# A change to a kernel

A Trainium2 kernel in Tile. Each change is traced through the code before it is run; then its result is given, and at the end why.

## The inputs

The reference program's inputs, by name, type and shape:

~~~text
x: float32 [3125, 256]
src: int32 [103125]
dst: int32 [103125]
edge_attr_64: float32 [103125, 64]
L0_gnn_W_message: float32 [320, 256]
L0_gnn_mlp_W0: float32 [256, 256]
L0_gnn_mlp_b0: float32 [256]
L0_gnn_mlp_W1: float32 [256, 256]
L0_gnn_mlp_b1: float32 [256]
L0_gnn_mlp_W2: float32 [256, 256]
L0_gnn_mlp_b2: float32 [256]
L0_gnn_ln_aggr_scale: float32 [256]
L0_gnn_ln_aggr_bias: float32 [256]
L0_gnn_ln_out_scale: float32 [256]
L0_gnn_ln_out_bias: float32 [256]
L0_mix_Wq: float32 [4, 256, 256]
L0_mix_Wk: float32 [4, 256, 256]
L0_mix_Wv: float32 [4, 256, 256]
L0_mix_Wo: float32 [4, 256, 256]
L0_mix_bo: float32 [4, 256]
L0_mix_ln1_g: float32 [4, 256]
L0_mix_ln1_b: float32 [4, 256]
L0_mix_W1: float32 [4, 256, 1024]
L0_mix_b1: float32 [4, 1024]
L0_mix_W2: float32 [4, 1024, 256]
L0_mix_b2: float32 [4, 256]
L0_mix_ln2_g: float32 [4, 256]
L0_mix_ln2_b: float32 [4, 256]
L0_ffn_W_gat: float32 [256, 16]
L0_ffn_att_src: float32 [4, 4]
L0_ffn_att_dst: float32 [4, 4]
L0_ffn_b_gat: float32 [16]
L0_ffn_ln_gamma: float32 [16]
L0_ffn_ln_beta: float32 [16]
L0_ffn_W1: float32 [4, 256, 512]
L0_ffn_b1: float32 [4, 512]
L0_ffn_W2: float32 [4, 512, 256]
L0_ffn_b2: float32 [4, 256]
L0_ffn_edge_index: int32 [2, 65536]
~~~

## The kernel

This version passes the check below. Parts that the changes do not touch are left out, as marked.

~~~python
from contextlib import ExitStack
import concourse.bass as bass
import concourse.tile as tile
from concourse import mybir
from concourse.masks import make_identity
from concourse._compat import with_exitstack
F32 = mybir.dt.float32
BF16 = mybir.dt.bfloat16
I32 = mybir.dt.int32
F16 = mybir.dt.float16
AF = mybir.ActivationFunctionType
ALU = mybir.AluOpType
AX = mybir.AxisListType
PSUM = bass.MemoryType.PSUM
DRAM = bass.MemoryType.DRAM
P = 128
N = 3125
NT = 25
NP = NT * P
LAST = N - (NT - 1) * P
D = 256
DE = 64
DM = D + DE
E = 103125
KB = 4
EB = KB * P
TM = -(-E // P)
EP = TM * P
# ... lines 29 to 37 left out
TE = E2 // P
NEXP = 4
GC = 8
SRC = 4096
# ... lines 42 to 47 left out
PAIRS = [list(range(c, min(c + 2, NT))) for c in range(0, NT, 2)]
CHUNKS = [list(range(c, min(c + 4, NT))) for c in range(0, NT, 4)]
@with_exitstack
def kernel_body(ctx: ExitStack, tc: tile.TileContext, a: dict, out: bass.AP):
    nc = tc.nc
    ctx.enter_context(nc.allow_non_contiguous_dma(reason="short vectors by partition"))
    V, S, G, T = nc.vector, nc.scalar, nc.gpsimd, nc.tensor
    const = ctx.enter_context(tc.tile_pool(name="const", bufs=1))
    state = ctx.enter_context(tc.tile_pool(name="state", bufs=1))
    small = ctx.enter_context(tc.tile_pool(name="small", bufs=4))
    dram = ctx.enter_context(tc.tile_pool(name="dram", bufs=1, space=DRAM))
# ... lines 59 to 66 left out
    before = const.tile([P, P], F32, name="before")
    G.affine_select(out=before, in_=ones, pattern=[[1, P]], compare_op=ALU.is_gt, fill=0.0,
                    base=0, channel_multiplier=-1)
    after = const.tile([P, P], F32, name="after")
    G.affine_select(out=after, in_=ones, pattern=[[-1, P]], compare_op=ALU.is_gt, fill=0.0,
# ... lines 72 to 83 left out
    G.iota(spare, pattern=[[0, 1]], base=N, channel_multiplier=1, allow_small_or_imprecise_dtypes=True)
    ids = const.tile([P, P], F32, name="ids")
    G.iota(ids, pattern=[[1, P]], base=0, channel_multiplier=0, allow_small_or_imprecise_dtypes=True)
    zero = const.tile([P, DM], F32, name="zero")
# ... lines 88 to 165 left out
    run_d = dram.tile([EP + NP, DM], F32, name="run_d")
    nc.sync.dma_start(run_d[EP:, :].rearrange("(p k) c -> p k c", p=P),
                      zero.rearrange("p (o c) -> p o c", o=1).to_broadcast([P, NT, DM]))
    dst_p = a["dst"][:EP].rearrange("(p t) -> p t", t=TM)
    src_i = mi.tile([P, TM], I32, name="src_i")
    nc.sync.dma_start(src_i, a["src"][:EP].rearrange("(p t) -> p t", t=TM))
    dst_f = mi.tile([P, TM], F32, name="dst_f")
    dx = ExitStack()
    dstx = dx.enter_context(tc.tile_pool(name="dx", bufs=1)).tile([P, TM + 1], I32, name="dstx")
    V.memset(dstx[:, 0:1], -1)
    nc.sync.dma_start(dstx[:, 1:], dst_p)
    nc.sync.dma_start(dstx[1:P, 0:1], dst_p[0:P - 1, TM - 1:TM])
# ... lines 178 to 180 left out
    stay = mi.tile([P, TM], BF16, name="stay")
    falls = small.tile([P, 1], F32, name="falls")
    V.tensor_tensor(stay, dstx[:, 1:], dstx[:, :TM], op=ALU.is_lt)
    V.tensor_reduce(falls, stay, AX.X, ALU.max)
    V.tensor_tensor(stay, dstx[:, 1:], dstx[:, :TM], op=ALU.is_equal)
    V.tensor_copy(dst_f, dstx[:, 1:])
    lastd = state.tile([P, 1], F32, name="lastd")
    V.tensor_copy(lastd, dstx[:, TM:])
# ... lines 189 to 191 left out
    G.iota(never, pattern=[[0, 1]], base=0, channel_multiplier=1, allow_small_or_imprecise_dtypes=True)
# ... lines 193 to 195 left out
    V.tensor_tensor(cont, dstx[:, TM:], nxt, op=ALU.is_equal)
    dx.close()
    ps = pg.tile([P, DM], F32, name="ps_g")
# ... lines 199 to 203 left out
    V.tensor_tensor(cont, cont, in_order, op=ALU.mult)
    uns_i = state.tile([P, 1], I32, name="uns_i")
    V.tensor_copy(uns_i, unsorted)
    def message_batch(gb, acc, b):
# ... lines 208 to 215 left out
        m = gb.tile([P, KB, DM], F32, name="g_m", bufs=2)
# ... lines 217 to 224 left out
        for t in range(KB):
            G.indirect_dma_start(out=m[:, t, :D], out_offset=None, in_=xn_d,
                                 in_offset=bass.IndirectOffsetOnAxis(ap=si[:, t:t + 1], axis=0))
# ... lines 228 to 236 left out
        V.tensor_tensor(away, away, n_seen, op=ALU.mult)
        to = gb.tile([P, KB], I32, name="g_to", bufs=3)
        V.tensor_tensor(to, di, away, op=ALU.add)
        for t in range(KB):
            ps = pg.tile([P, DM], F32, name="ps_g")
            T.matmul(ps, same[:, t, :], m[:, t, :], start=True, stop=True)
            o = gb.tile([P, DM], F32, name="g_o", bufs=6)
            S.copy(o, ps)
            G.indirect_dma_start(out=acc[(b * KB + t) % NACC],
                                 out_offset=bass.IndirectOffsetOnAxis(ap=to[:, t:t + 1], axis=0),
                                 in_=o, in_offset=None, compute_op=ALU.add)
    flag = nc.values_load(uns_i[0:1, 0:1], min_val=0, max_val=1)
    with tc.If(flag > 0):
        acc = [dram.tile([AR, DM], F32, name=f"acc{r}") for r in range(NACC)]
        for r in range(NACC):
            nc.sync.dma_start(acc[r].rearrange("(p k) c -> p k c", p=P),
                              zero.rearrange("p (o c) -> p o c", o=1).to_broadcast([P, AR // P, DM]))
        with tc.tile_pool(name="gb", bufs=2) as gb:
            for b in range(NB):
                message_batch(gb, acc, b)
            for t in range(NT):
                part = []
                for r in range(NACC):
                    m = gb.tile([P, DM], F32, name="g_part", tag="g_o", bufs=6)
# ... lines 261 to 264 left out
                nc.sync.dma_start(run_d[EP + t * P:EP + (t + 1) * P, :], part[0])
# ... lines 266 to 269 left out
    with tc.tile_pool(name="tmp", bufs=1) as tmp:
# ... lines 271 to 274 left out
        V.tensor_single_scalar(d, e, 5, op=ALU.logical_shift_right)
# ... lines 276 to 279 left out
        V.scalar_tensor_tensor(pairs0, e, float(SRC), e_src, op0=ALU.mult, op1=ALU.add)
    bins = const.tile([P, P, GC], F16, name="bins")
    G.iota(bins, pattern=[[1, P], [0, GC]], base=0, channel_multiplier=0, allow_small_or_imprecise_dtypes=True)
    bin_p = const.tile([P, 1], F32, name="bin_p")
    G.iota(bin_p, pattern=[[0, 1]], base=0, channel_multiplier=1, allow_small_or_imprecise_dtypes=True)
# ... lines 285 to 295 left out
    sum_i = state.tile([P, NT], I32, name="sum_i")
# ... lines 297 to 302 left out
    def ends_begin():
        offs = etile("offs")
        G.iota(node_n, pattern=[[P, NT]], base=0, channel_multiplier=1, allow_small_or_imprecise_dtypes=True)
        G.iota(offs, pattern=[[P, NT]], base=0, channel_multiplier=0, allow_small_or_imprecise_dtypes=True)
        V.tensor_scalar(last_t, offs, -1.0, lastd, op0=ALU.mult, op1=ALU.add)
        V.tensor_scalar(prev_t, offs, -1.0, prevd, op0=ALU.mult, op1=ALU.add)
        V.tensor_scalar(whole_t, last_t, never, None, op0=ALU.max)
        V.tensor_scalar(above, node_n, 0.5, None, op0=ALU.add)
    def ends_tile(t):
        le = mw.tile([P, P], F32, name="le", tag="hn", bufs=5)
        V.tensor_scalar(le, ids, whole_t[:, t:t + 1], None, op0=ALU.is_ge)
        T.matmul(whole_ps[:, t:t + 1], le, ones[:, :1], start=True, stop=True, skip_group_check=True)
        own = mw.tile([P, P], F32, name="own_p", tag="hn", bufs=5)
        V.scalar_tensor_tensor(own, ids, prev_t[:, t:t + 1], le, op0=ALU.is_ge, op1=ALU.subtract)
        for k, (c0, c1) in enumerate(((0, TM // 2), (TM // 2, TM))):
            ps = pa.tile([P, 512], F32, name="ps_a")
            T.matmul(ps[:, :c1 - c0], own, dst_f[:, c0:c1], start=True, stop=True)
            hit = mw.tile([P, TM // 2], BF16, name="d_hit", tag="hn", bufs=5)
            V.tensor_scalar(hit, ps[:, :c1 - c0], above[:, t:t + 1], None, op0=ALU.is_lt, op1=ALU.add,
                            accum_out=cnt2n[:, k, t:t + 1])
    def ends_done():
        cnt = etile("cnt_n")
        V.tensor_tensor(cnt, cnt2n[:, 0, :], cnt2n[:, 1, :], op=ALU.add)
        V.scalar_tensor_tensor(cnt, whole_ps, float(TM), cnt, op0=ALU.mult, op1=ALU.add)
        cnt_d = dram.tile([1 + NP, 1], F32, name="cnt_d")
        nc.sync.dma_start(cnt_d[0:1, :], zero[0:1, 0:1])
        nc.sync.dma_start(cnt_d[1:, :].rearrange("(c p) o -> p (c o)", p=P), cnt)
        own_n = etile("own_n")
        nc.sync.dma_start(own_n, cnt_d[:NP, :].rearrange("(c p) o -> p (c o)", p=P))
        V.tensor_tensor(has_m, cnt, own_n, op=ALU.is_gt)
        V.tensor_scalar(has_m, has_m, unsorted, None, op0=ALU.max)
        V.tensor_scalar(cnt, cnt, -1.0, 0.0, op0=ALU.add, op1=ALU.max)
        V.tensor_scalar(node_n, node_n, float(EP), None, op0=ALU.add)
        V.tensor_tensor(node_n, node_n, cnt, op=ALU.subtract)
        V.scalar_tensor_tensor(cnt, node_n, unsorted, cnt, op0=ALU.mult, op1=ALU.add)
        V.tensor_copy(sum_i, cnt)
    msgs = ExitStack()
    mg = msgs.enter_context(tc.tile_pool(name="mg", bufs=1))
    last_m = state.tile([P, DM], F32, name="last_m")
    attr = a["edge_attr_64"]
    def attributes(m, t0, k):
        full, rest = divmod(E, TM)
        cols = min(max(rest - t0, 0), k)
        if cols == k:
            ap = attr[t0:t0 + 1, :]
            src = bass.AP(ap.tensor, ap.offset, [[TM * DE, full + 1], [DE, k], [1, DE]])
            nc.sync.dma_start(m[:full + 1, :k, D:], src)
            return
        V.memset(m[:, :k, D:], 0.0)
        src = attr[:full * TM, :].rearrange("(p t) d -> p t d", t=TM)[:, t0:t0 + k, :]
        for p0, p1 in ((0, 112), (112, full)):
            nc.sync.dma_start(m[p0:p1, :k, D:], src[p0:p1])
        if cols:
            nc.sync.dma_start(m[full:full + 1, :cols, D:],
                              attr[full * TM + t0:full * TM + t0 + cols, :].rearrange("(o t) d -> o t d", o=1))
    later = mybir.DependencyInfo(mybir.DependencyClass.NoSync, mybir.DependencyReason.SCHED_ONLY)
    STARTS = list(range(0, TM, KM))
    chunks = []
    def gather_chunk():
        t0 = STARTS[len(chunks)]
        k = min(KM, TM - t0)
        m = mg.tile([P, KM, DM], F32, name="m_run", bufs=3)
        attributes(m, t0, k)
        for t in range(k):
            last_gather[0] = G.indirect_dma_start(
                out=m[:, t, :D], out_offset=None, in_=xn_d,
                in_offset=bass.IndirectOffsetOnAxis(ap=src_i[:, t0 + t:t0 + t + 1], axis=0))
        chunks.append(m)
    def sum_up(c, pinned):
        j, t = divmod(c, KM)
        m = chunks[j]
        k = min(KM, TM - STARTS[j])
        if c:
            before_m = m[:, t - 1, :] if t else chunks[j - 1][:, KM - 1, :]
            add = V.scalar_tensor_tensor(m[:, t, :], before_m, stay[:, c:c + 1], m[:, t, :],
                                         op0=ALU.mult, op1=ALU.add)
            if pinned:
                tc.keep_in_program_order(add)
        if t == k - 1:
            nc.sync.dma_start(run_d[:EP, :].rearrange("(p t) c -> p t c", t=TM)[:, STARTS[j]:STARTS[j] + k, :], m[:, :k, :])
            if c == TM - 1:
                V.tensor_copy(last_m, m[:, t, :])
        if j and t == 0 and len(chunks) < len(STARTS):
            gather_chunk()
    last_gather = [None]
    for _ in range(3):
# ... lines 389 to 396 stand in the diff
            pinned = False
            clock["columns"] += 1
            if clock["columns"] == TM:
                for _ in range(len(jobs) - N_JOBS + ENDS):
                    jobs.pop(0)[1]()
# ... lines 402 to 408 stand in the diff
        mi_open.close()
        pw = early.enter_context(tc.tile_pool(name="pw", bufs=1))
        wk2 = early.enter_context(tc.tile_pool(name="wk2", bufs=1))
        wm = pw.tile([P, 3, D], F32, name="wm")
        nc.sync.dma_start(wm[:, 0:2, :], a["L0_gnn_W_message"][0:D, :].rearrange("(c p) n -> p c n", p=P))
        nc.sync.dma_start(wm[:DE, 2, :], a["L0_gnn_W_message"][D:DM, :])
        gw = [weight(pw, a[f"L0_gnn_mlp_W{i}"], 2, D, f"gw{i}") for i in range(3)]
        gbias = [by_column(pw, a[f"L0_gnn_mlp_b{i}"], 2, f"gbias{i}") for i in range(3)]
        ga = by_column(pw, a["L0_gnn_ln_aggr_scale"], 2, "ga")
        gab = by_column(pw, a["L0_gnn_ln_aggr_bias"], 2, "gab")
        go = by_row(pw, a["L0_gnn_ln_out_scale"], D, "go")
# ... lines 420 to 429 stand in the diff
            k, n0, w = len(c), c[0] * P, len(c) * P
            for i, t in enumerate(c):
                goes_on = wk2.tile([P, P], F32, name="goes_on")
                V.tensor_scalar(goes_on, ids, last_t[:, t:t + 1], cont, op0=ALU.is_equal, op1=ALU.mult)
# ... lines 434 to 439 stand in the diff
            cmv = small.tile([P, 4, 2], F32, name="cmv")
            for i, t in enumerate(c):
                ps = pt.tile([P, 512], F32, name="ps_t")
# ... lines 443 to 466 stand in the diff
                        T.matmul(ps[:, :w], gw[i][:, kc, m * P:(m + 1) * P], h[:, kc, :w], start=kc == 0, stop=kc == 1)
                    S.activation(h2[:, m, :w], ps[:, :w], AF.Relu if i < 2 else AF.Identity, bias=gbias[i][:, m:m + 1])
# ... lines 469 to 474 stand in the diff
                for m in range(2):
# ... lines 476 to 482 stand in the diff
            else:
                V.memset(xin, 0.0)
                nc.sync.dma_start(xin[:LAST, 0, :], a["x"][n0:N, :])
            for i, t in enumerate(c):
                normed(h0[:, i, :], h0[:, i, :], r, i)
                V.tensor_tensor(h0[:, i, :], h0[:, i, :], go, op=ALU.mult)
# ... lines 489 to 497 stand in the diff
    cum2 = so.tile([P, LO], F32, name="cum2")
    clock["placed"] = 0
    def one_hot(t, dig, n, name, bufs):
        o = so.tile([P, n, GC], F16, name=name, bufs=bufs)
        V.tensor_tensor(o, bins[:, :n, :], dig[:, t:t + GC].rearrange("p (o t) -> p o t", o=1).to_broadcast([P, n, GC]),
                        op=ALU.is_equal)
        return o
    def one_hots(t):
        return one_hot(t, hi, P, "oh_hi", 2), one_hot(t, lo, LO, "oh_lo", 3)
    def count_group(t):
        ohh, ohl = one_hots(t)
        for i in range(GC):
            T.matmul(table, ohh[:, :, i], ohl[:, :, i], start=t + i == 0, stop=t + i == TE - 1, skip_group_check=True)
    def starts():
        cnt2 = so.tile([P, LO], F32, name="cnt2")
        V.tensor_copy(cnt2, table)
        V.tensor_tensor_scan(cum2, ones[:, :LO], cnt2, 0.0, op0=ALU.mult, op1=ALU.add)
        ps = pg.tile([P, LO], F32, name="ps_g")
        T.matmul(ps[:, :1], before, cum2[:, LO - 1:], start=True, stop=True)
        V.tensor_tensor(cum2, cum2, cnt2, op=ALU.subtract)
        base2 = so.tile([P, 1], F32, name="base2")
        V.tensor_copy(base2, ps[:, :1])
        V.tensor_scalar(cum2, cum2, base2, None, op0=ALU.add)
        nc.sync.dma_start(start_d, cum2)
    def place_group(t):
        late = looks.pop() if looks else None
        if t < TE:
            hr = so.tile([P, P, GC], F16, name="hr", bufs=2)
            nc.sync.dma_start(hr.rearrange("p e t -> p (e t)"),
                              row_h[t // GC].rearrange("(o e) t -> o (e t)", o=1).to_broadcast([P, P * GC]))
            ohT = so.tile([P, P, GC], F16, name="ohT", bufs=2)
            V.tensor_scalar(ohT, hr, bin_p, None, op0=ALU.is_equal)
            ohh, ohl = one_hots(t)
            if t == 0:
                T.matmul(table, ident, cum2, start=True, stop=False, skip_group_check=True)
            near = so.tile([P, LO], F16, name="near", bufs=2)
            S.activation(near, table, AF.Identity, bias=half)
            rest = so.tile([P, LO], F16, name="rest", bufs=2)
            V.scalar_tensor_tensor(rest, table, half, near, op0=ALU.add, op1=ALU.subtract)
            cnt = pg.tile([P, LO, GC - 1], F32, name="ps_g")
            for i in range(GC):
                if i < GC - 1:
                    T.matmul(cnt[:, :, i], ohh[:, :, i], ohl[:, :, i], start=True, stop=True)
                T.matmul(table, ohh[:, :, i], ohl[:, :, i], start=False, stop=t + i == TE - 1, skip_group_check=True)
            run = so.tile([P, LO, GC - 1], F16, name="run", bufs=2)
            V.tensor_tensor_scan(run.rearrange("p l i -> p (l i)"), goes.rearrange("p l i -> p (l i)"),
                                 cnt.rearrange("p l i -> p (l i)"), 0.0, op0=ALU.mult, op1=ALU.add)
            earlier = so.tile([P, GC, P], F16, name="earlier", bufs=2)
            for i0 in range(0, GC, 4):
                ps = pt.tile([P, 4, P], F32, name="ps_t")
                for i in range(4):
                    T.matmul(ps[:, i, :], ident_h, mask, start=True, stop=False)
                    T.matmul(ps[:, i, :], ohT[:, :, i0 + i], ohT[:, :, i0 + i], start=False, stop=True)
                S.activation(earlier[:, i0:i0 + 4, :], ps, AF.Relu)
            looks.append((t, ohT, ohl, near, rest, run, earlier))
        if late:
            t, ohT, ohl, near, rest, run, earlier = late
            look = pg.tile([P, GC, LO], F32, name="ps_g")
            for i in range(GC):
                T.matmul(look[:, i, :], ohT[:, :, i], near, start=True, stop=False)
                T.matmul(look[:, i, :], ohT[:, :, i], rest, start=False, stop=False)
                if i:
                    T.matmul(look[:, i, :], ohT[:, :, i], run[:, :, i - 1], start=False, stop=False)
                T.matmul(look[:, i, :], earlier[:, i, :], ohl[:, :, i], start=False, stop=True)
            own = so.tile([P, GC, LO], F32, name="own_bin", bufs=1)
            V.scalar_tensor_tensor(own, look, E2 / 2, ohl.rearrange("p l i -> p i l"), op0=ALU.add, op1=ALU.mult)
            with nc.allow_low_precision(reason="sums of integers below 2**24"):
                V.tensor_reduce(place[:, t:t + GC], own, AX.X, ALU.add)
            clock["placed"] = t + GC
    looks = []
    def send(t):
        with tc.issue_after(last_gather[0].ins):
            i = G.indirect_dma_start(out=by_dst, out_offset=bass.IndirectOffsetOnAxis(ap=place[:, t:t + 1], axis=0),
                                     in_=pairs0[:, t:t + 1], in_offset=None)
        tc.declare_no_dep(i.ins, group="by_dst", reason="each place is written once")
        tc.add_to_no_dep_group("by_dst", i.ins)
    jobs = [(1.5, lambda t=t: count_group(t)) for t in range(0, TE, GC)]
    jobs += [(3.0, starts), (1.0, lambda: edge_ranges())]
    jobs += [(1.0, ends_begin)] + [(2.3, lambda t=t: ends_tile(t)) for t in range(NT)] + [(3.0, ends_done)]
    ENDS = len(jobs)
    jobs += [(4.5, lambda t=t: place_group(t)) for t in range(0, TE + GC, GC)]
    N_JOBS = len(jobs)
    spare_us = [0.0]
    def beside(us):
        spare_us[0] = min(spare_us[0] + us, 20.0)
        while jobs and jobs[0][0] <= spare_us[0]:
            job_us, job = jobs.pop(0)
            spare_us[0] -= job_us
            job()
            pace(job_us)
    QS = DH ** (-0.25)
    groups = {}
    def next_hT(c, g, b):
        first = c[0] // 8 * 8 if c[0] < 24 else 16
        if c[0] == first:
            last = first + 7 if first < 16 else NT - 1
            groups[first] = rstd_of(mv[:, first:last + 1, :], eps5)
        r = groups[first]
        hn = []
        for i, t in enumerate(c):
            h = mw.tile([P, D], F32, name="hn", bufs=5)
            normed(h, xm[:, t, :], r, t - first)
            hn.append(h)
        transposed(hT[:, :, c[0] * P:(c[-1] + 1) * P], hn, g, b)
    def finish(c):
        k, n0, w = len(c), c[0] * P, len(c) * P
        cmv = small.tile([P, 4, 2], F32, name="cmv")
        for i0 in range(0, k, 2):
            ts = c[i0:i0 + 2]
            gx = mw.tile([P, 2, D], F32, name="gx", tag="qT", bufs=4)
            nc.sync.dma_start(gx[:, :len(ts), :], gx_d[ts[0] * P:(ts[-1] + 1) * P, :].rearrange("(c p) d -> p c d", p=P))
            V.tensor_tensor(xm[:, ts[0]:ts[-1] + 1, :], gx[:, :len(ts), :], xm[:, ts[0]:ts[-1] + 1, :], op=ALU.add)
        for i, t in enumerate(c):
            stats(xm[:, t, :], cmv[:, i, :])
        r = rstd_of(cmv[:, :k, :], eps5)
        z = []
        for i, t in enumerate(c):
            h = mw.tile([P, D], F32, name="hn", bufs=5)
            normed(h, xm[:, t, :], r, i)
            z.append(h)
        transposed(hT[:, :, n0:n0 + w], z)
        for t in c:
            ps = pg.tile([P, HG], F32, name="ps_g")
            for kc in range(2):
                T.matmul(ps, hT[:, kc, t * P:(t + 1) * P], wg[:, kc, :], start=kc == 0, stop=kc == 1)
            V.tensor_copy(tab[:, t, :HG], ps)
        for i in range(2):
            prod = small.tile([P, 4, HG], F32, name="prod", bufs=2)
            V.tensor_tensor(prod[:, :k, :], tab[:, c[0]:c[-1] + 1, :HG],
                            att[i].rearrange("p (o f) -> p o f", o=1).to_broadcast([P, k, HG]), op=ALU.mult)
            V.tensor_reduce(tab[:, c[0]:c[-1] + 1, HG + H4 * i:HG + H4 * (i + 1)],
                            prod[:, :k, :].rearrange("p t (h e) -> p t h e", h=H4), AX.X, ALU.add)
        nc.sync.dma_start(tab_d[n0:n0 + w, :].rearrange("(c p) f -> p c f", p=P), tab[:, c[0]:c[-1] + 1, :])
        for t in c:
            i = G.indirect_dma_start(out=tgt_d, out_offset=bass.IndirectOffsetOnAxis(ap=start_i[:, t:t + 1], axis=0),
                                     in_=tab[:, t, HG + H4:], in_offset=None)
            tc.declare_no_dep(i.ins, group="tgt", reason="each place is written once")
            tc.add_to_no_dep_group("tgt", i.ins)
    wg = weight(state, a["L0_ffn_W_gat"], 2, HG, "wg")
    att = [by_row(state, a[nm].rearrange("h e -> (h e)"), HG, nm[-7:])
           for nm in ("L0_ffn_att_src", "L0_ffn_att_dst")]
    has = state.tile([P, NT], F32, name="has")
    end_i = state.tile([P, NT], I32, name="end_i")
    start_i = state.tile([P, NT], I32, name="start_i")
    away = state.tile([P, NT], F32, name="away_n")
    G.iota(away, pattern=[[P, NT]], base=E2, channel_multiplier=1, allow_small_or_imprecise_dtypes=True)
    tgt_d = dram.tile([E2 + NP, H4], F32, name="tgt_d")
    nc.sync.dma_start(tgt_d[:E2, :].rearrange("(p a b) h -> p a (b h)", p=P, b=DE),
                      zero[:, :DE * H4].rearrange("p (o h) -> p o h", o=1).to_broadcast([P, TE // DE, DE * H4]))
    def edge_ranges():
        start = small.tile([P, NT], F32, name="start", bufs=1)
        end = small.tile([P, NT], F32, name="end", bufs=1)
        start_f = start_d.rearrange("a b -> (a b)")
        nc.sync.dma_start(start, start_f[0:NP].rearrange("(c p) -> p c", p=P))
        nc.sync.dma_start(end, start_f[1:NP + 1].rearrange("(c p) -> p c", p=P))
        V.tensor_tensor(has, end, start, op=ALU.is_gt)
        V.tensor_scalar(end_i, end, -1.0, 0.0, op0=ALU.add, op1=ALU.max)
        V.tensor_tensor(start, start, away, op=ALU.subtract)
        V.tensor_tensor(start, start, has, op=ALU.mult)
        V.tensor_tensor(start_i, start, away, op=ALU.add)
    edges = {}
# ... lines 659 to 672 stand in the diff
        reset = so.tile([P, TE], F32, name="reset", tag="hr", bufs=2)
        V.tensor_scalar(reset, keep, -1.0, BIG, op0=ALU.add, op1=ALU.mult)
        si = so.tile([P, TE], I32, name="si", tag="oh_hi", bufs=2)
        src = so.tile([P, TE], I32, name="src", tag="earlier", bufs=2)
        V.tensor_single_scalar(src, srt, SRC - 1, op=ALU.bitwise_and)
        V.tensor_scalar(si, src, float(N - 1), None, op0=ALU.min)
        whole = state.tile([P, 1], F32, name="whole")
        V.tensor_reduce(whole, keep, AX.X, ALU.min)
        whole_r = state.tile([P, 1], F32, name="whole_r")
        V.tensor_scalar(whole_r, whole, -1.0, BIG, op0=ALU.add, op1=ALU.mult)
        d0 = state.tile([P, 1], I32, name="d0")
        ends_f = small.tile([P, 2], F32, name="ends_f", bufs=1)
        V.tensor_copy(ends_f[:, 0:1], tgt[:, 0:1])
        V.tensor_copy(ends_f[:, 1:2], tgt[:, TE - 1:])
        V.tensor_scalar(d0, ends_f[:, 0:1], float(N - 1), None, op0=ALU.min)
        ends_in = state.tile([P, 1], F32, name="ends_in")
        out_f = small.tile([P, 1], F32, name="out_f", bufs=1)
        V.tensor_copy(out_f, bound[:, 1:2])
        V.tensor_tensor(out_f, out_f, ends_f[:, 1:2], op=ALU.is_equal)
        V.tensor_tensor(ends_in, ends_f[:, 0:1], ends_f[:, 1:2], op=ALU.is_equal)
        V.tensor_tensor(ends_in, ends_in, out_f, op=ALU.mult)
        V.tensor_scalar(ends_in, ends_in, -1.0, 1.0, op0=ALU.mult, op1=ALU.add)
        V.tensor_tensor(ends_in, ends_in, keep[:, 0:1], op=ALU.mult)
        first_t = state.tile([P, NT], F32, name="first_t")
        G.iota(first_t, pattern=[[P, NT]], base=0, channel_multiplier=0, allow_small_or_imprecise_dtypes=True)
        V.tensor_scalar(first_t, first_t, -1.0, ends_f[:, 0:1], op0=ALU.mult, op1=ALU.add)
        edges.update(keep=keep, reset=reset, si=si, whole=whole, whole_r=whole_r, d0=d0, ends_in=ends_in, first_t=first_t)
    for t in range(NT):
        stats(xm[:, t, :], mv[:, t, :])
    for l in range(DEPTH):
        g1 = by_column(mx, a["L0_mix_ln1_g"][l], 2, "g1")
        b1n = by_column(mx, a["L0_mix_ln1_b"][l], 2, "b1n")
        wk = weight(mx, a["L0_mix_Wk"][l], 2, D, "wk")
        wv = weight(mx, a["L0_mix_Wv"][l], 2, D, "wv")
        wq = weight(mx, a["L0_mix_Wq"][l], 2, D, "wq")
        wo = weight(mx, a["L0_mix_Wo"][l], 2, D, "wo")
        bo = by_row(mx, a["L0_mix_bo"][l], D, "bo")
        V.tensor_scalar_mul(bo, bo, 1.0 / HEADS)
        g2 = by_column(mx, a["L0_mix_ln2_g"][l], 2, "g2")
        b2n = by_column(mx, a["L0_mix_ln2_b"][l], 2, "b2n")
        w1 = weight(mx, a["L0_mix_W1"][l], 2, FF, "w1")
        b1 = by_column(mx, a["L0_mix_b1"][l], FF // P, "b1")
        w2 = weight(mx, a["L0_mix_W2"][l], FF // P, D, "w2")
        b2s = bias_rows(mx, a["L0_mix_b2"][l], "b2")
        kT = mx.tile([P, 2, NP], F32, name="kT", tag="kg")
        V.memset(kT[:, :, N:], 0.0)
        kmaxs = small.tile([P, 2, len(CHUNKS)], F32, name="kmaxs", bufs=2)
        for c in CHUNKS:
            next_hT(c, g1, b1n)
            n0, n1 = c[0] * P, min((c[-1] + 1) * P, N)
            for m in range(2):
                ps = pa.tile([P, 512], F32, name="ps_a")
                for kc in range(2):
                    T.matmul(ps[:, :n1 - n0], wk[:, kc, m * P:(m + 1) * P], hT[:, kc, n0:n1],
                             start=kc == 0, stop=kc == 1)
                V.tensor_reduce(kmaxs[:, m, c[0] // 4:c[0] // 4 + 1], ps[:, :n1 - n0], AX.X, ALU.max)
                S.copy(kT[:, m, n0:n1], ps[:, :n1 - n0])
            pace(5.5 * len(c) / 4)
            beside(3.0)
        kmax = small.tile([P, 2], F32, name="kmax")
        V.tensor_reduce(kmax, kmaxs, AX.X, ALU.max)
        V.tensor_scalar_mul(kmax, kmax, -QS)
        ksum = small.tile([P, 2], F32, name="ksum")
        for m in range(2):
            S.activation(kT[:, m, :N], kT[:, m, :N], AF.Exp, bias=kmax[:, m:m + 1], scale=QS,
                         accum_out=ksum[:, m:m + 1])
        V.reciprocal(ksum, ksum)
        def query(c):
            k, w = len(c), len(c) * P
            ps = pa.tile([P, 2, D], F32, name="ps_a")
# ... lines 743 to 748 stand in the diff
            qm = small.tile([P, 2 * HEADS, 1], F32, name="qm")
            V.tensor_reduce(qm[:, :nh, :], ps_q, AX.X, ALU.max)
            V.tensor_tensor(q[:, :nh, :], ps_q, qm[:, :nh, :].to_broadcast([P, nh, DH]), op=ALU.subtract)
            S.activation(q[:, :nh, :], q[:, :nh, :], AF.Exp, scale=QS)
            qs = small.tile([P, 2 * HEADS, 1], F32, name="qs")
            V.tensor_reduce(qs[:, :nh, :], q[:, :nh, :], AX.X, ALU.add)
            V.reciprocal(qs[:, :nh, :], qs[:, :nh, :])
            V.tensor_tensor(q[:, :nh, :], q[:, :nh, :], qs[:, :nh, :].to_broadcast([P, nh, DH]), op=ALU.mult)
            qT = mw.tile([P, 2, 2 * P], F32, name="qT", tag="qT", bufs=4)
            ps = pt.tile([P, 512], F32, name="ps_t")
            qf = q.rearrange("p h d -> p (h d)")
            for m in range(2):
# ... lines 761 to 766 stand in the diff
        ctxT = pg.tile([P, 2, P], F32, name="ps_g")
        for t in range(NT):
            ps = pa.tile([P, 512], F32, name="ps_a")
            for kc in range(2):
                T.matmul(ps[:, :D], hT[:, kc, t * P:(t + 1) * P], wv[:, kc, :], start=kc == 0, stop=kc == 1)
            for m in range(2):
                T.transpose(ps[:, D + m * P:D + (m + 1) * P], kT[:, m, t * P:(t + 1) * P], ident)
            vk = mw.tile([P, 2, D], F32, name="vk", bufs=2)
            S.copy(vk.rearrange("p a d -> p (a d)"), ps)
            for m in range(2):
                T.matmul(ctxT[:, m, :], vk[:, 0, m * P:(m + 1) * P], vk[:, 1, m * P:(m + 1) * P],
                         start=t == 0 and m == 0, stop=t == NT - 1, skip_group_check=True)
            pace(1.6)
            if t % 2:
                beside(3.0)
        cT = mw.tile([P, 2, P], F32, name="cT", bufs=1)
        for m in range(2):
            V.tensor_tensor(cT[:, m, :], ctxT[:, m, :], blocks, op=ALU.mult)
        ps = pa.tile([P, 2, D], F32, name="ps_a")
        for m in range(2):
            T.matmul(ps[:, m, :], cT[:, m, :], wo[:, m, :], start=True, stop=True)
        co = mw.tile([P, 2, D], F32, name="co", bufs=1)
        for m in range(2):
            V.scalar_tensor_tensor(co[:, m, :], ps[:, m, :], ksum[:, m:m + 1], bo, op0=ALU.mult, op1=ALU.add)
        for j, c in enumerate(PAIRS):
            k, qT = len(c), ahead[j]
            if j + AHEAD < len(PAIRS):
                ahead.append(query(PAIRS[j + AHEAD]))
            ps = pa.tile([P, 2, D], F32, name="ps_a")
# ... lines 796 to 806 stand in the diff
            n0, n1 = c[0] * P, (c[-1] + 1) * P
            gT = []
            for f in range(FF // P):
                ps = pa.tile([P, 512], F32, name="ps_a")
                for kc in range(2):
                    T.matmul(ps[:, :n1 - n0], w1[:, kc, f * P:(f + 1) * P], hT[:, kc, n0:n1],
                             start=kc == 0, stop=kc == 1)
                gf = gT_all[:, (c[0] // 4 * (FF // P) + f) % 12, :]
                S.activation(gf[:, :n1 - n0], ps[:, :n1 - n0], AF.Gelu, bias=b1[:, f:f + 1])
                gT.append(gf)
                pace(1.75 * len(c) / 4)
            for i0 in range(0, len(c), 2):
                ts = c[i0:i0 + 2]
                k = len(ts)
                ps = pa.tile([P, 2, D], F32, name="ps_a")
                T.matmul(ps[:, :k, :], ones_b, b2s[:, :k, :], start=True, stop=False, skip_group_check=True)
                for i in range(k):
                    for f in range(FF // P):
                        T.matmul(ps[:, i, :], gT[f][:, (i0 + i) * P:(i0 + i + 1) * P], w2[:, f, :],
                                 start=False, stop=f == FF // P - 1, skip_group_check=True)
                    pace(3.5)
                V.tensor_tensor(xm[:, ts[0]:ts[-1] + 1, :], ps[:, :k, :], xm[:, ts[0]:ts[-1] + 1, :], op=ALU.add)
                if l < DEPTH - 1:
                    for t in ts:
# ... lines 831 to 839 stand in the diff
    sorted_edges()
    early.close()
    yp = ctx.enter_context(tc.tile_pool(name="yp", bufs=1))
    ex = ctx.enter_context(tc.tile_pool(name="ex", bufs=1))
    ga_pool = ctx.enter_context(tc.tile_pool(name="gat", bufs=1))
    y_all = yp.tile([P, NEXP - 1, NT, D], F32, name="y_all")
    def gtile(shape, name, dt=F32, **k):
        return ga_pool.tile(shape, dt, name=name, **k)
    NCH = HG + H4
    CW = 32
    first = gtile([P, ROW], "first_row")
    G.indirect_dma_start(out=first, out_offset=None, in_=tab_d,
                         in_offset=bass.IndirectOffsetOnAxis(ap=edges["d0"][:, :1], axis=0))
    run2_d = dram.tile([E2, ROW], F32, name="run2_d")
    by_edge = run2_d.rearrange("(p t) f -> p t f", t=TE)
    tgt_p = tgt_d[:E2, :].rearrange("(p t) h -> p t h", t=TE)
    keep, reset, si = edges["keep"], edges["reset"], edges["si"]
    def gathered(j):
        rows_c = gtile([P, CW, ROW], "rows_c", bufs=3)
        for t in range(j * CW, (j + 1) * CW):
            g = G.indirect_dma_start(out=rows_c[:, t - j * CW, :], out_offset=None, in_=tab_d,
                                     in_offset=bass.IndirectOffsetOnAxis(ap=si[:, t:t + 1], axis=0))
        return rows_c, g
    def edge_chunk(j, rows_c, before_c, after):
        def exp(x):
            i = S.activation(x, x, AF.Exp)
            if after is not None:
                tc.add_manual_dep(i.ins, after.ins.name, later, reason="gathers take longer than planned")
        t0 = j * CW
        tg = gtile([P, CW, H4], "tg", bufs=2)
        nc.sync.dma_start(tg, tgt_p[:, t0:t0 + CW, :])
        kc, rc = keep[:, t0:t0 + CW], reset[:, t0:t0 + CW]
        ad = gtile([P, H4, CW], "ad", bufs=2)
        ev = gtile([P, H4, CW], "ev", bufs=2)
        m = gtile([P, H4, CW + 1], "m_c", bufs=2)
        if j == 0:
            V.memset(m[:, :, 0], -BIG)
        else:
            V.tensor_copy(m[:, :, 0], before_c["m"][:, :, CW])
        for h in range(H4):
            init = first[:, HG + H4 + h:HG + H4 + h + 1] if j == 0 else before_c["ad"][:, h, CW - 1:CW]
            V.tensor_tensor_scan(ad[:, h, :], kc, tg[:, :, h], init, op0=ALU.mult, op1=ALU.add)
        V.tensor_tensor(ev, ad, rows_c[:, :, HG:HG + H4].rearrange("p t h -> p h t"), op=ALU.add)
        V.scalar_tensor_tensor(ev, ev, 0.2, ev, op0=ALU.mult, op1=ALU.max)
        for h in range(H4):
            V.tensor_tensor_scan(m[:, h, 1:], rc, ev[:, h, :], m[:, h, 0:1], op0=ALU.add, op1=ALU.max)
        V.tensor_tensor(ev, ev, m[:, :, 1:], op=ALU.subtract)
        exp(ev)
        mr = gtile([P, H4, CW], "mr", bufs=2)
        V.tensor_tensor(mr, m[:, :, :CW], m[:, :, 1:], op=ALU.subtract)
        V.tensor_tensor(mr, mr, rc.rearrange("p (o t) -> p o t", o=1).to_broadcast([P, H4, CW]), op=ALU.add)
        exp(mr)
        V.tensor_copy(rows_c[:, :, HG:NCH].rearrange("p t h -> p h t"), ev)
        for h in range(H4):
            V.tensor_tensor(rows_c[:, :, 4 * h:4 * h + 4], rows_c[:, :, 4 * h:4 * h + 4],
                            ev[:, h, :].rearrange("p (t o) -> p t o", o=1).to_broadcast([P, CW, 4]), op=ALU.mult)
        V.tensor_copy(rows_c[:, :, NCH:].rearrange("p t h -> p h t"), m[:, :, 1:])
        for ch in range(NCH):
            h = ch // 4 if ch < HG else ch - HG
            init = 0.0 if j == 0 else before_c["rows"][:, CW - 1, ch:ch + 1]
            V.tensor_tensor_scan(rows_c[:, :, ch], mr[:, h, :], rows_c[:, :, ch], init, op0=ALU.mult, op1=ALU.add)
        nc.sync.dma_start(by_edge[:, t0:t0 + CW, :], rows_c)
        return {"m": m, "ad": ad, "rows": rows_c}
    hh_of = {}
    def y_of(e, t):
        if e < NEXP - 1:
            return y_all[:, e, t, :]
        c0, i = t // 4 * 512, t % 4
        if t == NT - 1:
            return hT[:, :, c0:c0 + P]
        return hT[:, i // 2, c0 + i % 2 * D:c0 + i % 2 * D + D]
    def expert(e):
        we1 = weight(ex, a["L0_ffn_W1"][e], 2, FF2, "we1")
        we2 = weight(ex, a["L0_ffn_W2"][e], FF2 // P, D, "we2")
        be1 = by_column(ex, a["L0_ffn_b1"][e], FF2 // P, "be1")
        be2 = bias_rows(ex, a["L0_ffn_b2"][e], "be2")
        for c in CHUNKS:
            w = len(c) * P
            hh = []
            for f in range(FF2 // P):
# ... lines 920 to 942 left out
        rows_j, after = taken[0], None
# ... lines 944 to 993 left out
    for t in range(NT):
        G.indirect_dma_start(out=sums[:, t, :], out_offset=None, in_=run2_d,
                             in_offset=bass.IndirectOffsetOnAxis(ap=end_i[:, t:t + 1], axis=0))
# ... lines 997 to 1011 left out
    V.scalar_tensor_tensor(own, own, 0.2, own, op0=ALU.mult, op1=ALU.max)
# ... lines 1013 to 1018 left out
    V.tensor_tensor(mt, mc, own, op=ALU.max)
    me = node(H4, "me")
    V.tensor_tensor(me, sums[:, :, NCH:], wide(has, H4), op=ALU.mult)
    V.tensor_tensor(me, me, wide(none, H4), op=ALU.add)
    V.tensor_tensor(mt, mt, me, op=ALU.max)
    parts = [me, mc, own]
    for x in parts:
        V.tensor_tensor(x, x, mt, op=ALU.subtract)
# ... lines 1027 to 1031 left out
    V.tensor_tensor(den, den, den2, op=ALU.add)
    V.tensor_tensor(den, den, own, op=ALU.add)
# ... lines 1034 to 1036 left out
        V.tensor_tensor(x, x, den, op=ALU.mult)
# ... lines 1038 to 1046 left out
        V.tensor_tensor(ag, ag, ag2, op=ALU.add)
# ... lines 1048 to 1050 left out
        V.tensor_tensor(ag, ag, v, op=ALU.mult if i == 1 else ALU.add)
# ... lines 1052 to 1071 left out
    V.tensor_tensor(by_head(ag), sc_j, sc_e, op=ALU.is_gt)
    V.tensor_tensor(by_head(ag2), sc_j, sc_e, op=ALU.is_equal)
    V.tensor_tensor(ag2, ag2, ahead.rearrange("p (o e) j -> p o (e j)", o=1).to_broadcast([P, NT, HG]), op=ALU.mult)
    V.tensor_tensor(ag, ag, ag2, op=ALU.add)
    gate = node(NEXP, "gate")
    V.tensor_reduce(gate, by_head(ag), AX.X, ALU.add)
    V.tensor_scalar(gate, gate, 1.5, None, op0=ALU.is_lt)
    best = node(1, "best")
    V.tensor_reduce(best, sc, AX.X, ALU.max)
    V.tensor_tensor(sc, sc, best.to_broadcast([P, NT, NEXP]), op=ALU.subtract)
    S.activation(sc, sc, AF.Exp)
    V.tensor_tensor(gate, gate, sc, op=ALU.mult)
    V.tensor_reduce(best, gate, AX.X, ALU.add)
    V.reciprocal(best, best)
    V.tensor_tensor(gate, gate, best.to_broadcast([P, NT, NEXP]), op=ALU.mult)
    for c in PAIRS:
# ... lines 1088 to 1115 left out
~~~

## The check

Each version is built for the chip and then run in the instruction-level simulator with its race detector on. The run must end, and the outputs must be finite and agree with the reference within bounds. A version can fail by a data race, a semaphore race, a deadlock, NaN or inf, wrong values, a read of memory that it has not written, or a refusal by the build. The simulator fills memory that was never written with NaN and refuses most reads of bytes that still belong to an earlier tile. Tile gives a tile its slot at its first write; tiles of one tag take their slots in the order in which the code first writes them, while other ready work may be reordered; a deadlock over slots is found when the kernel is built.

## Change 1, to the kernel above

~~~diff
--- before.py
+++ after.py
@@ -389,8 +389,14 @@
         gather_chunk()
     FIRST, COLUMN = 46.0, 1.38
     clock = {"now": 0.0, "columns": 0, "sent": 0}
+    pieces = []
+    def piece():
+        if next(pieces[0], True):
+            pieces.pop(0)
     def pace(us):
         clock["now"] += us
+        if pieces:
+            piece()
         pinned = True
         while clock["columns"] < TM and FIRST + COLUMN * (clock["columns"] + 1) <= clock["now"]:
             sum_up(clock["columns"], pinned)
@@ -402,7 +408,7 @@
                 msgs.close()
                 message_nodes()
         while (clock["columns"] == TM and clock["sent"] < clock["placed"]
-               and FIRST + COLUMN * (TM + NT + clock["sent"] - 16) <= clock["now"]):
+               and FIRST + COLUMN * (TM + NT + clock["sent"] - 32) <= clock["now"]):
             send(clock["sent"])
             clock["sent"] += 1
     def message_nodes():
@@ -420,10 +426,11 @@
         gob = by_row(pw, a["L0_gnn_ln_out_bias"], D, "gob")
         fetched = {}
         def fetch(c):
-            agg = wk2.tile([P, 2, DM], F32, name="aggr", bufs=4)
+            agg = wk2.tile([P, 2, DM], F32, name="aggr", bufs=3)
             for i, t in enumerate(c):
-                G.indirect_dma_start(out=agg[:, i, :], out_offset=None, in_=run_d,
-                                     in_offset=bass.IndirectOffsetOnAxis(ap=sum_i[:, t:t + 1], axis=0))
+                last_gather[0] = G.indirect_dma_start(
+                    out=agg[:, i, :], out_offset=None, in_=run_d,
+                    in_offset=bass.IndirectOffsetOnAxis(ap=sum_i[:, t:t + 1], axis=0))
             fetched[c[0]] = agg
         def pair(c):
             agg = fetched[c[0]]
@@ -434,6 +441,7 @@
                 ps = pg.tile([P, DM], F32, name="ps_g")
                 T.matmul(ps, goes_on, last_m, start=True, stop=True)
                 V.scalar_tensor_tensor(agg[:, i, :], agg[:, i, :], has_m[:, t:t + 1], ps, op0=ALU.mult, op1=ALU.add)
+                yield False
             xr = wk2.tile([P, 2, D], F32, name="xr", bufs=2)
             nc.sync.dma_start(xr[:, :k, :], xn_d[n0:n0 + w, :].rearrange("(c p) d -> p c d", p=P))
             h0 = wk2.tile([P, 2, D], F32, name="h0", bufs=2)
@@ -443,24 +451,28 @@
                 for kc in range(3):
                     kw = P if kc < 2 else DE
                     T.transpose(ps[:kw, kc * P:(kc + 1) * P], agg[:, i, kc * P:kc * P + kw], ident)
-                aT = wk2.tile([P, 3, P], F32, name="aT", tag="gh2")
+                aT = wk2.tile([P, 3, P], F32, name="aT", tag="gh2", bufs=2)
                 S.copy(aT[:, 0:2, :].rearrange("p c n -> p (c n)"), ps[:, :2 * P])
                 S.copy(aT[:DE, 2, :], ps[:DE, 2 * P:3 * P])
+                yield False
                 ps = pa.tile([P, 512], F32, name="ps_a")
                 for kc in range(3):
                     kw = P if kc < 2 else DE
                     T.matmul(ps[:, :D], aT[:kw, kc, :], wm[:kw, kc, :], start=kc == 0, stop=kc == 2)
                 V.scalar_tensor_tensor(h0[:, i, :], ps[:, :D], 0.0, xr[:, i, :], op0=ALU.max, op1=ALU.add)
                 stats(h0[:, i, :], cmv[:, i, :])
-            if c[0] + 8 < NT:
-                fetch(PAIRS[c[0] // 2 + 4])
+                yield False
+            if c[0] + 6 < NT:
+                fetch(PAIRS[c[0] // 2 + 3])
             r = rstd_of(cmv[:, :k, :], eps6)
             for i in range(k):
                 normed(h0[:, i, :], h0[:, i, :], r, i)
+            yield False
             h = wk2.tile([P, 2, 2 * P], F32, name="gh", bufs=2)
             transposed(h[:, :, :w], [h0[:, i, :] for i in range(k)], ga, gab)
+            yield False
             for i in range(3):
-                h2 = wk2.tile([P, 2, 2 * P], F32, name="gh2", tag="gh2")
+                h2 = wk2.tile([P, 2, 2 * P], F32, name="gh2", tag="gh2", bufs=2)
                 for m in range(2):
                     ps = pa.tile([P, 512], F32, name="ps_a")
                     for kc in range(2):
@@ -469,6 +481,7 @@
                 hs = wk2.tile([P, 2, 2 * P], F32, name="gh", bufs=2)
                 V.tensor_tensor(hs[:, :, :w], h[:, :, :w], h2[:, :, :w], op=ALU.add)
                 h = hs
+                yield False
             cmv = small.tile([P, 4, 2], F32, name="cmv")
             for i in range(k):
                 ps = pt.tile([P, 512], F32, name="ps_t")
@@ -476,7 +489,9 @@
                     T.transpose(ps[:, m * P:(m + 1) * P], h[:, m, i * P:(i + 1) * P], ident)
                 V.tensor_tensor(h0[:, i, :], ps[:, :D], xr[:, i, :], op=ALU.add)
                 stats(h0[:, i, :], cmv[:, i, :])
+            yield False
             r = rstd_of(cmv[:, :k, :], eps6)
+            yield False
             xin = wk2.tile([P, 2, D], F32, name="xin")
             if c[-1] < NT - 1:
                 nc.sync.dma_start(xin, a["x"][n0:n0 + w, :].rearrange("(c p) d -> p c d", p=P))
@@ -489,9 +504,9 @@
                 V.tensor_tensor(h0[:, i, :], h0[:, i, :], gob, op=ALU.add)
                 V.tensor_tensor(h0[:, i, :], h0[:, i, :], xin[:, i, :], op=ALU.add)
             nc.sync.dma_start(gx_d[n0:n0 + w, :].rearrange("(c p) d -> p c d", p=P), h0[:, :k, :])
-        for c in PAIRS[:4]:
+        for c in PAIRS[:3]:
             fetch(c)
-        jobs.extend((9.0, lambda c=c: pair(c)) for c in PAIRS)
+        pieces.extend(pair(c) for c in PAIRS)
     place = so.tile([P, TE], I32, name="place")
     by_dst = dram.tile([E2, 1], I32, name="by_dst")
     start_d = dram.tile([P, LO], F32, name="start_d")
@@ -659,14 +674,14 @@
     def sorted_edges():
         by_p = by_dst.rearrange("(p t) o -> p (t o)", t=TE)
         srt = so.tile([P, TE], I32, name="srt", tag="pairs")
-        nc.sync.dma_start(srt, by_p)
+        tc.keep_in_program_order(nc.sync.dma_start(srt, by_p))
         bound = small.tile([P, 2], I32, name="bound", bufs=1)
-        V.memset(bound, -SRC)
+        tc.keep_in_program_order(V.memset(bound, -SRC))
         nc.sync.dma_start(bound[1:P, 0:1], by_p[0:P - 1, TE - 1:])
         nc.sync.dma_start(bound[0:P - 1, 1:2], by_p[1:P, 0:1])
-        V.tensor_single_scalar(bound, bound, 12, op=ALU.arith_shift_right)
+        tc.keep_in_program_order(V.tensor_single_scalar(bound, bound, 12, op=ALU.arith_shift_right))
         tgt = so.tile([P, TE], I32, name="tgt", tag="ohT", bufs=2)
-        V.tensor_single_scalar(tgt, srt, 12, op=ALU.logical_shift_right)
+        tc.keep_in_program_order(V.tensor_single_scalar(tgt, srt, 12, op=ALU.logical_shift_right))
         keep = so.tile([P, TE], F32, name="keep", tag="hr", bufs=2)
         V.tensor_tensor(keep[:, 1:], tgt[:, 1:], tgt[:, :TE - 1], op=ALU.is_equal)
         V.tensor_tensor(keep[:, 0:1], tgt[:, 0:1], bound[:, 0:1], op=ALU.is_equal)
@@ -743,6 +758,7 @@
             for i, t in enumerate(c):
                 for kc in range(2):
                     T.matmul(ps[:, i, :], hT[:, kc, t * P:(t + 1) * P], wq[:, kc, :], start=kc == 0, stop=kc == 1)
+            pace(1.8)
             q = mw.tile([P, 2 * HEADS, DH], F32, name="q", bufs=2)
             nh = k * HEADS
             ps_q = ps[:, :k, :].rearrange("p t (h d) -> p (t h) d", h=HEADS)
@@ -761,6 +777,7 @@
                 for i in range(k):
                     T.transpose(ps[:, m * w + i * P:m * w + (i + 1) * P], qf[:, i * D + m * P:i * D + (m + 1) * P], ident)
             S.copy(qT[:, :, :w], ps[:, :2 * w].rearrange("p (m n) -> p m n", m=2))
+            pace(1.8)
             return qT
         AHEAD = 2
         ahead = [query(c) for c in PAIRS[:AHEAD]]
@@ -796,11 +813,11 @@
             for i in range(k):
                 for m in range(2):
                     T.matmul(ps[:, i, :], qT[:, m, i * P:(i + 1) * P], co[:, m, :], start=m == 0, stop=m == 1)
+            pace(1.9)
             V.tensor_tensor(xm[:, c[0]:c[-1] + 1, :], ps[:, :k, :], xm[:, c[0]:c[-1] + 1, :], op=ALU.add)
             for t in c:
                 stats(xm[:, t, :], mv[:, t, :])
-            pace(7.3)
-            beside(0.0 if clock["columns"] < TM else 9.0)
+            pace(1.8)
         gT_all = mx.tile([P, 12, 512], F32, name="gT", tag="kg")
         for c in CHUNKS:
             next_hT(c, g2, b2n)
@@ -831,9 +848,9 @@
                         stats(xm[:, t, :], mv[:, t, :])
                 beside(12.0)
             if l == DEPTH - 1:
-                while clock["columns"] < TM or jobs:
-                    pace(5.0)
-                    beside(9.0)
+                while clock["columns"] < TM or jobs or pieces:
+                    pace(2.0)
+                    beside(3.0)
                 finish(c)
     while clock["sent"] < TE:
         pace(COLUMN)
~~~

### Trace

1. The hunks, in diff order.
 - `pieces`, `piece()`: `pace` now advances one generator step per call.
 - Send threshold: `- 16` becomes `- 32`; G scatters into `by_dst`.
 - `aggr` bufs 4 to 3; each fetch gather is stored in `last_gather[0]`.
 - `pair` becomes a generator, with yields after SBUF stages; `aT`/`gh2` get `bufs=2`; the prefetch distance goes from 4 pairs to 3.
 - The initial fetch covers `PAIRS[:3]`; the pairs leave `jobs` and go into `pieces`.
 - `sorted_edges`: four instructions are wrapped in `tc.keep_in_program_order`.
 - `query`: `pace(1.8)` after the matmuls and after the final copy.
 - Attention loop: `pace(1.9)` before the `xm` add, `pace(1.8)` at the end, `beside` removed.
 - Last layer: the drain loop also waits for `pieces`.

2. Generator control. `next(pieces[0], True)` returns False at each yield and True at exhaustion, which pops the entry. Steps for k=2: 2 yields (goes_on), 4 in the transpose loop, 1 after `normed`, 1 after `transposed`, 3 for the layers, 1 after the statistics, 1 after `rstd_of`. That is 13 yields, so 14 calls. For the last pair, [24], it is 10 yields and 11 calls. Can `next` re-enter a running generator? The printed body of `pair` calls no `pace` or `beside`, and the jobs call neither; `beside` calls `pace` after `job()` returns. `message_nodes` runs inside `pace`, after that call's `if pieces` test, so the first step comes at the next `pace`. No re-entry is visible. `k`, `h`, `cmv`, `r` and `ps` are locals of each generator.

3. Prefetch indices. Initial fetches are pairs 0, 1, 2. Pair 0 has c[0]=0: 6<25 fetches PAIRS[3]. Middle, c[0]=12: 18<25 fetches PAIRS[9]. c[0]=18: 24<25 fetches PAIRS[12], the last. c[0]=20: 26 is not below 25. All 13 are fetched, each before `fetched[c[0]]` is read. With three slots, does fetch j+3 need the slot of j too early? The last read of `agg` j is its `T.transpose`, and `fetch` stands after that whole loop. It closes.

4. Tags and space. `gh2` and `aT` share tag `gh2` and both now state 2. `aggr` loses 2*320*4 = 2560 bytes per partition, and `gh2` gains one 2*256*4 = 2048. The net is a 512-byte reduction. `gh` with two slots: transposed `h` in 0, first `hs` in 1, second `hs` in 0 after the first add has read `h`. `h0` and `xr` have two slots and one generator runs at a time; `goes_on` and `xin` are each consumed within their step.

5. Does any PSUM tile stay open across a yield? goes_on: `ps` is read by `scalar_tensor_tensor` before the yield. The first transpose step: both `S.copy` reads precede it. The message matmul: read by the V add. Each layer: `S.activation` reads inside the m loop. Final transposes: the V add reads. None crosses.

6. The opposite case is a caller holding a PSUM tile while a piece allocates. In `query`, `ps` (tag `ps_a`) is filled, `pace(1.8)` runs, then `V.tensor_reduce(qm...)` and the subtract read it. A layer piece writes two `ps_a` tiles. Could the second need the slot of the query's tile? The releasing reads are V instructions that depend on the query matmuls and on earlier code (the subtract also needs a `q` slot that an earlier query frees), not on the piece, so they can become ready and may be scheduled ahead of the blocked matmul. The `pace(1.9)` case is the same: the `xm` add depends on finished matmuls alone.

7. The sharper case is `pace(3.5)` in the feed-forward, between i=0 and i=1 of one `ps`. There the release needs later matmuls on T. Those depend on `gT` and `w2`, written by S and DMA, not on the piece, so they can be placed before a blocked piece matmul. Pool depths are in omitted lines; the order found contains no cycle. The same point could already flush `ends_tile`, two `ps_a` tiles each. TensorE `start` bits: per the Trainium skill's PSUM page, `first_mm` clears its own 2 KiB bank only, and two live tiles never share a bank, so the interleaved groups keep their sums.

8. Small tiles. `cmv` has four slots; a pair keeps one live across yields, and `finish` runs only after the pieces end. `r` crosses one yield. `groups[16]` serves chunks 16, 20 and 24 while pieces call `rstd_of`; its tile lines are left out. The releasing `normed` reads `xm` and that `r` and writes an `hn` tile, with no data dependence on a pair, so with enough slots likely no wait returns to itself.

9. Pinned adds in `sum_up` now fall inside `query`. Does an add pinned on V wait for something after it? It reads `m`, `stay` and the earlier column; the gathers precede it in code. Pieces begin only when columns equals TM, so no pinned add follows a piece. Mid-query closing of `mi_open` comes after the flush of the ends jobs that read `dst_f`, and tile releases guard the reuse.

10. Sends. The condition still demands `sent < placed`, so `place[:, t:t+1]` was written by an earlier instruction; -32 changes only when. `issue_after(last_gather[0].ins)` points at a gather already traced on G. The fetch gather waits for an `aggr` slot freed by a pair, and pairs read nothing of `by_dst`. No loop closes.

11. `sorted_edges`. Pinned `srt` on SP waits for all sends, and `while clock["sent"] < TE` precedes it. `bound` has one tile; the `ohT` slots for `tgt` were last read in `place_group`, whose final call at t=TE empties `looks`. Every pinned instruction needs only earlier code, so program order is a valid order. The memset is followed by the DMAs into `bound`, which the tracker orders, then the shift.

12. Draining. Removing `beside` delays jobs. At the last layer the loop runs while columns<TM or jobs or pieces remain; each trip adds 3.0 to the spare time (cap 20), above the largest cost 4.5 after two trips, and one or more pieces. It ends. It sits before `finish(c)` of the first chunk, so all of `gx_d` is written by code before its first read. `early.close()` follows later, when `pw` and `wk2` are idle.

13. Weighing. The riskiest new access is a piece's `ps_a` matmul while the caller's `ps` is open; it closes because the caller's remaining matmuls and V reads depend on nothing in the piece. Residual risk lies in unseen pool depths and helper tags. The forecast is a pass.

Verdict before the run: it passes the check (chance of passing: 77 in 100).

### Result

The version passed the check. It also gave the right result on a Trainium2 chip.

## Why change 1 passed

A near version was refused by the build:

~~~text
ValueError: Not enough space for pool "wk2" with 28.5 kb per partition, max_allocated=0 in MemoryType.SB. There was 27.96875 kb per partition left
  Pool allocated at kernel.py:417
  line 1130, in kernel: kernel_body(tc, aps, out)
~~~

From that version to this one:

~~~diff
--- before.py
+++ after.py
@@ -427,5 +427,5 @@
         fetched = {}
         def fetch(c):
-            agg = wk2.tile([P, 2, DM], F32, name="aggr", bufs=4)
+            agg = wk2.tile([P, 2, DM], F32, name="aggr", bufs=3)
             for i, t in enumerate(c):
                 last_gather[0] = G.indirect_dma_start(
@@ -463,6 +463,6 @@
                 stats(h0[:, i, :], cmv[:, i, :])
                 yield False
-            if c[0] + 8 < NT:
-                fetch(PAIRS[c[0] // 2 + 4])
+            if c[0] + 6 < NT:
+                fetch(PAIRS[c[0] // 2 + 3])
             r = rstd_of(cmv[:, :k, :], eps6)
             for i in range(k):
@@ -505,5 +505,5 @@
                 V.tensor_tensor(h0[:, i, :], h0[:, i, :], xin[:, i, :], op=ALU.add)
             nc.sync.dma_start(gx_d[n0:n0 + w, :].rearrange("(c p) d -> p c d", p=P), h0[:, :k, :])
-        for c in PAIRS[:4]:
+        for c in PAIRS[:3]:
             fetch(c)
         pieces.extend(pair(c) for c in PAIRS)
~~~

The place most easily broken is the SBUF budget of `wk2`. From the code, in bytes per partition:

- `aggr`: 2*320*4 = 2560 a slot
- `goes_on`: 512
- `xr`, `h0`, `gh`: 4096 each, two slots of 2048
- `xin`: 2048
- tag `gh2`: the larger of 1536 (`aT`) and 2048 (`h2`), times two slots = 4096

With `aggr` at `bufs=4` this is 10240 + 18944 = 29184 bytes, exactly the 28.5 kb of the near version's message. It had 27.96875 kb, 28640 bytes, so it was 544 over. The second `gh2` slot cost 2048 while the fourth `aggr` slot stayed.

Here `bufs=3` gives 7680 + 18944 = 26624 bytes, 26.0 kb, leaving 2016 bytes. The version before the change took 26.5 kb: four `aggr` slots and one `gh2` slot, at the pool's `bufs=1`.

The prefetch moves with the slot count: `PAIRS[:3]` fills three slots, and `fetch(PAIRS[c[0] // 2 + 3])` follows the last `T.transpose` that reads this pair's `agg`, so each new gather has a slot that this pair frees. The deciding rule is the message's: a pool must fit the space left per partition.

The trace in hindsight. The forecast was right. Step 4 decided it: `aggr` gives up 2560 bytes and `gh2` takes 2048, a net 512 less than a pool that already fitted; the recount is 27136 to 26624. Step 3 supplied the matching slot reuse. Step 4 did not total the pool, and step 13 ranked an open PSUM tile above the space, which is where the near version broke. Steps 7 and 8 leave PSUM pool depths and helper tags to left-out lines, and step 7's "the order found contains no cycle" was a judgement about the scheduler. The result settles that the build found no slot deadlock in this version; the separate chip run gave the right result.

To carry over. When a change adds a slot to one tag of a nearly full SBUF pool, total the pool in bytes by tag, taking the largest tile of a shared tag. When slots are taken from a prefetched tile, check that the initial fetches and the fetch distance shrink with them.
